# A change to a kernel

A Trainium2 kernel in Tile. Each change is traced through the code before it is run; then its result is given, and at the end why.

## The inputs

The reference program's inputs, by name, type and shape:

~~~text
L0_attn_a_x: float32 [2, 2048, 256]
L0_attn_a_gamma: float32 [256]
L0_attn_a_w_qkva: float32 [768, 256]
L0_attn_b_W_q: float32 [256, 1024]
L0_attn_b_W_k: float32 [256, 1024]
L0_attn_b_W_v: float32 [256, 1024]
L0_attn_b_W_o: float32 [1024, 256]
L0_ffn_W1: float32 [1024, 256]
L0_ffn_b1: float32 [1024]
L0_ffn_W2: float32 [256, 1024]
L0_ffn_b2: float32 [256]
~~~

## The kernel

This version passes the check below.

~~~python
from contextlib import ExitStack
import concourse.bass as bass
import concourse.tile as tile
from concourse import mybir
from concourse.masks import make_identity, make_upper_triangular
from concourse._compat import with_exitstack
FP = mybir.dt.float32
AF = mybir.ActivationFunctionType
ALU = mybir.AluOpType
AX = mybir.AxisListType
P = 128
B, T, D = 2, 2048, 256
ND = D // P
FF = 4 * D
NF = FF // P
H, DK = 16, 64
NPR = H * DK // P
NCH = B * T // P
CPB = T // P
BC = 4
BT = BC * P
NBLK = T // BT
CH = 64
HC = 2
HT = HC * P
LN_EPS = 1e-5
RMS_EPS = 1e-12
@with_exitstack
def kernel_body(
    ctx: ExitStack,
    tc: tile.TileContext,
    x: bass.AP,
    gamma: bass.AP,
    wqkva_t: bass.AP,
    w_q: bass.AP,
    w_k: bass.AP,
    w_v: bass.AP,
    w_o: bass.AP,
    w1_t: bass.AP,
    b1: bass.AP,
    w2_t: bass.AP,
    b2: bass.AP,
    out: bass.AP,
):
    nc = tc.nc
    xf = x.rearrange("b t d -> (b t) d")
    of = out.rearrange("b t d -> (b t) d")
    const = ctx.enter_context(tc.tile_pool(name="const", bufs=1))
    psum = ctx.enter_context(tc.tile_pool(name="psum", bufs=8, space=bass.MemoryType.PSUM))
    def bank(shape, name):
        return psum.tile(shape, FP, tag="ps", name=name)
    x_sb = const.tile([P, NCH, D], FP, name="x_sb")
    wqkva = const.tile([P, ND, 3 * D], FP, name="wqkva")
    gam = const.tile([P, ND], FP, name="gam")
    b1_sb = const.tile([P, NF], FP, name="b1_sb")
    b2_sb = const.tile([P, D], FP, name="b2_sb")
    w1 = const.tile([P, ND, FF], FP, name="w1")
    w2 = const.tile([P, NF, D], FP, name="w2")
    wq = const.tile([P, ND, H * DK], FP, name="wq")
    wk = const.tile([P, ND, H * DK], FP, name="wk")
    wv = const.tile([P, ND, H * DK], FP, name="wv")
    wo = const.tile([P, NPR, D], FP, name="wo")
    blocks = [b * CPB + k * BC for k in range(NBLK) for b in range(B)]
    def rows(ap, g0, n):
        return ap[g0 * P : (g0 + n) * P, :].rearrange("(c p) d -> p c d", p=P)
    for g0 in blocks:
        nc.sync.dma_start(out=x_sb[:, g0 : g0 + BC, :], in_=rows(xf, g0, BC))
    nc.gpsimd.dma_start(out=wqkva, in_=wqkva_t.rearrange("(c p) e -> p c e", p=P))
    nc.gpsimd.dma_start(out=gam, in_=gamma)
    nc.gpsimd.dma_start(out=w1, in_=w1_t.rearrange("(c p) e -> p c e", p=P))
    nc.gpsimd.dma_start(out=w2, in_=w2_t.rearrange("(c p) e -> p c e", p=P))
    nc.gpsimd.dma_start(out=b1_sb, in_=b1)
    nc.gpsimd.dma_start(out=b2_sb, in_=b2.partition_broadcast(P))
    for w_sb, w_in in ((wq, w_q), (wk, w_k), (wv, w_v), (wo, w_o)):
        nc.gpsimd.dma_start(out=w_sb, in_=w_in.rearrange("(c p) e -> p c e", p=P))
    ident = const.tile([P, P], FP, name="ident")
    make_identity(nc, ident)
    mask = const.tile([P, P], FP, name="mask")
    make_upper_triangular(nc, mask, val=1.0, diag=False)
    nc.gpsimd.affine_select(
        out=mask, in_=mask, compare_op=ALU.not_equal, fill=1.0, base=0,
        pattern=[[-1, P]], channel_multiplier=1,
    )
    mask2 = const.tile([P, CH], FP, name="mask2")
    for c in range(2):
        r = slice(c * CH, (c + 1) * CH)
        nc.gpsimd.tensor_copy(mask2[r, :], mask[r, r])
    ones = const.tile([P, P], FP, name="ones")
    nc.vector.memset(ones, 1.0)
    mhalf = const.tile([P, BC], FP, name="mhalf")
    nc.gpsimd.memset(mhalf, -0.5)
    def normed(pool, g0, n, rms=False):
        st = pool.tile([P, n, 6], FP, tag="st", name=f"st{g0}")
        mv = pool.tile([P, n, 2], FP, tag="mv", name=f"mv{g0}")
        rs = pool.tile([P, n], FP, tag="rs", name=f"rs{g0}")
        for c in range(n):
            nc.vector.bn_stats(st[:, c, :], x_sb[:, g0 + c, :])
            nc.vector.bn_aggr(mv[:, c, :], st[:, c, :])
        var = mv[:, :, 1]
        nc.gpsimd.tensor_scalar_add(rs, var, LN_EPS)
        nc.gpsimd.tensor_tensor(rs, rs, mhalf[:, :n], ALU.pow)
        if rms:
            ss = pool.tile([P, n], FP, tag="ss", name=f"ss{g0}")
            nc.gpsimd.tensor_tensor(ss, var, rs, ALU.mult)
            nc.gpsimd.tensor_tensor(ss, ss, rs, ALU.mult)
            nc.gpsimd.tensor_scalar(ss, ss, float(D), RMS_EPS * RMS_EPS, ALU.mult, ALU.max)
            nc.gpsimd.tensor_tensor(ss, ss, mhalf[:, :n], ALU.pow)
            nc.gpsimd.tensor_scalar_mul(ss, ss, float(D) ** 0.5)
            nc.gpsimd.tensor_tensor(rs, rs, ss, ALU.mult)
        xn = pool.tile([P, n, D], FP, tag="xn", name=f"xn{g0}")
        for c in range(n):
            nc.vector.tensor_scalar(
                xn[:, c, :], x_sb[:, g0 + c, :], mv[:, c, 0:1], rs[:, c : c + 1],
                ALU.subtract, ALU.mult,
            )
        xnT = pool.tile([P, ND, n * P], FP, tag="xnT", name=f"xnT{g0}")
        for d in range(ND):
            pt = bank([P, n * P], f"pt{g0}_{d}")
            for c in range(n):
                nc.tensor.transpose(
                    pt[:, c * P : (c + 1) * P], xn[:, c, d * P : (d + 1) * P], ident
                )
            if rms:
                nc.scalar.activation(xnT[:, d, :], pt, AF.Copy, scale=gam[:, d : d + 1])
            else:
                nc.scalar.copy(xnT[:, d, :], pt)
        return xnT
    def ternary(pool, w, name):
        wf = w.rearrange("p c e -> p (c e)")
        n = wf.shape[1]
        part = pool.tile([P, n // 64], FP, tag="part", name=f"part_{name}")
        nc.vector.tensor_reduce(
            part, wf.rearrange("p (a e) -> p a e", e=64), AX.X, ALU.add, apply_absolute_value=True
        )
        tot = pool.tile([P, 1], FP, tag="tot", name=f"tot_{name}")
        nc.vector.tensor_reduce(tot, part, AX.X, ALU.add)
        pm = bank([P, 1], f"pm_{name}")
        nc.tensor.matmul(pm, lhsT=ones, rhs=tot, start=True, stop=True)
        hs = pool.tile([P, 1], FP, tag="hs", name=f"hs_{name}")
        nc.vector.tensor_scalar(hs, pm, 1.0 / (P * n), 1e-8, ALU.mult, ALU.max)
        nc.vector.tensor_scalar_mul(hs, hs, 0.5)
        nhs = pool.tile([P, 1], FP, tag="nhs", name=f"nhs_{name}")
        nc.vector.tensor_scalar_mul(nhs, hs, -1.0)
        t = pool.tile([P, n], FP, tag="t", name=f"t_{name}")
        nc.vector.tensor_scalar(t, wf, hs, None, ALU.is_gt)
        nc.vector.scalar_tensor_tensor(t, wf, nhs, t, ALU.is_lt, ALU.subtract)
        nc.vector.tensor_tensor(t, wf, t, ALU.add)
        nc.vector.tensor_tensor(wf, wf, t, ALU.subtract)
    def scan_block(pool, g0, last):
        xnT = normed(pool, g0, BC, rms=True)
        for e in range(ND):
            ps = []
            for part in (2, 1, 0):
                pq = bank([P, BT], f"pq{g0}_{e}_{part}")
                col = part * D + e * P
                for d in range(ND):
                    nc.tensor.matmul(
                        pq, lhsT=wqkva[:, d, col : col + P], rhs=xnT[:, d, :],
                        start=(d == 0), stop=(d == ND - 1),
                    )
                ps.append(pq)
            pa, pkv, pq = ps
            a = pool.tile([P, BT], FP, tag="a", name=f"a{g0}_{e}")
            nc.scalar.activation(a, pa, AF.Sigmoid)
            sc = pool.tile([P, BT], FP, tag="sc", bufs=6, name=f"sc{g0}_{e}")
            before = last.get(e)
            nc.vector.tensor_tensor_scan(
                sc, a, pkv, 0.0 if before is None else before[:, BT - 1 : BT], ALU.mult, ALU.add
            )
            last[e] = sc
            y = pool.tile([P, BT], FP, tag="y", name=f"y{g0}_{e}")
            nc.vector.tensor_tensor(y, sc, pq, ALU.mult)
            py = bank([P, BC, P], f"py{g0}_{e}")
            for c in range(BC):
                nc.tensor.transpose(py[:, c, :], y[:, c * P : (c + 1) * P], ident)
            xs = x_sb[:, g0 : g0 + BC, e * P : (e + 1) * P]
            nc.vector.tensor_tensor(xs, xs, py, ALU.add)
    def ffn_block(pool, g0, store):
        xnT = normed(pool, g0, BC)
        hT = pool.tile([P, NF, BT], FP, tag="hT", name=f"hT{g0}")
        for f in range(NF):
            ph = bank([P, BT], f"ph{g0}_{f}")
            for d in range(ND):
                nc.tensor.matmul(
                    ph, lhsT=w1[:, d, f * P : (f + 1) * P], rhs=xnT[:, d, :],
                    start=(d == 0), stop=(d == ND - 1),
                )
            nc.scalar.activation(hT[:, f, :], ph, AF.Gelu, bias=b1_sb[:, f : f + 1])
        for c in range(0, BC, 2):
            po = bank([P, 2, D], f"po{g0}_{c}")
            for j in range(2):
                for f in range(NF):
                    nc.tensor.matmul(
                        po[:, j, :], lhsT=hT[:, f, (c + j) * P : (c + j + 1) * P], rhs=w2[:, f, :],
                        start=(f == 0), stop=(f == NF - 1),
                    )
            ob = pool.tile([P, 2, D], FP, tag="ob", name=f"ob{g0}_{c}")
            nc.vector.tensor_tensor(
                ob, po, b2_sb.unsqueeze(1).to_broadcast([P, 2, D]), ALU.add
            )
            xs = x_sb[:, g0 + c : g0 + c + 2, :]
            nc.gpsimd.tensor_tensor(xs, xs, ob, ALU.add)
        if store:
            nc.sync.dma_start(out=rows(of, g0, BC), in_=x_sb[:, g0 : g0 + BC, :])
    def attention(pool, state):
        halves = [slice(0, CH), slice(CH, P)]
        def feats(h, p):
            return slice(p * P + h * DK, p * P + (h + 1) * DK)
        steps = [(b, n) for n in range(CPB) for b in range(B)]
        d = [dict() for _ in steps]
        before = {}
        cur = {}
        def norm(s):
            b, n = steps[s]
            if n % HC == 0:
                cur[b] = normed(pool, b * CPB + n, HC)
            d[s]["xnT"] = cur[b]
            d[s]["o"] = (n % HC) * P
        def project_q(s):
            b, n = steps[s]
            if n % HC == 0:
                xnT = d[s]["xnT"]
                qT = pool.tile([P, NPR, HT], FP, tag="qT", bufs=2, name=f"qT{b}_{n}")
                for p0 in range(0, NPR, 2):
                    pq = bank([P, 2, HT], f"hq{b}_{n}_{p0}")
                    for j in range(2):
                        for e in range(ND):
                            nc.tensor.matmul(
                                pq[:, j, :], lhsT=wq[:, e, (p0 + j) * P : (p0 + j + 1) * P],
                                rhs=xnT[:, e, :], start=(e == 0), stop=(e == ND - 1),
                            )
                    nc.scalar.copy(qT[:, p0 : p0 + 2, :], pq)
                cur[b, "q"] = qT
            o = d[s]["o"]
            d[s]["qT"] = cur[b, "q"][:, :, o : o + P]
        def project(s, w, nm):
            b, n = steps[s]
            o = d[s]["o"]
            t = pool.tile([P, H * DK], FP, tag=nm, name=f"{nm}{b}_{n}")
            for h in range(2):
                pk = bank([P, 512], f"h{nm}{b}_{n}_{h}")
                for e in range(ND):
                    nc.tensor.matmul(
                        pk, lhsT=d[s]["xnT"][:, e, o : o + P], rhs=w[:, e, h * 512 : (h + 1) * 512],
                        start=(e == 0), stop=(e == ND - 1),
                    )
                nc.scalar.copy(t[:, h * 512 : (h + 1) * 512], pk)
            d[s][nm] = t
        def turned(src, s, nm):
            b, n = steps[s]
            t = pool.tile([P, NPR, P], FP, tag=nm, name=f"{nm}{b}_{n}")
            for g in range(2):
                pt = bank([P, 4, P], f"h{nm}{b}_{n}_{g}")
                for j in range(4):
                    nc.tensor.transpose(pt[:, j, :], src(4 * g + j), ident)
                nc.vector.tensor_copy(t[:, 4 * g : 4 * g + 4, :], pt)
            d[s][nm] = t
        mask8 = mask2.unsqueeze(1).to_broadcast([P, NPR, CH])
        def products(s, left, nm):
            b, n = steps[s]
            banks = [bank([P, NPR, CH], f"h{nm}{b}_{n}_{h}") for h in range(2)]
            for p in range(NPR):
                for c in range(2):
                    for h in range(2):
                        nc.tensor.matmul(
                            banks[h][halves[c], p, :], lhsT=d[s][left][halves[h], p, halves[c]],
                            rhs=d[s]["qT"][halves[h], p, halves[c]], start=True, stop=True,
                        )
            d[s][nm] = []
            for h in range(2):
                pm = pool.tile([P, NPR, CH], FP, tag=f"{nm}{h}", name=f"{nm}{b}_{n}_{h}")
                nc.vector.tensor_tensor(pm, banks[h], mask8, ALU.mult)
                d[s][nm].append(pm)
        def inter(s, sums, nm):
            b, n = steps[s]
            banks = [bank([P, NPR, CH], f"h{nm}{b}_{n}_{c}") for c in range(2)]
            for c in range(2):
                if d[s][sums][c] is None:
                    continue
                for p in range(NPR):
                    for h in range(2):
                        nc.tensor.matmul(
                            banks[c][halves[h], p, :], lhsT=d[s][sums][c][halves[h], p, :],
                            rhs=d[s]["qT"][halves[h], p, halves[c]],
                            start=(p == 0), stop=False, skip_group_check=True,
                        )
            d[s][nm + "b"] = banks
        def intra(s, sums, nat, pm, nm):
            b, n = steps[s]
            banks = d[s][nm + "b"]
            for p in range(NPR):
                for c in range(2):
                    for h in range(2):
                        nc.tensor.matmul(
                            banks[c][halves[h], p, :], lhsT=d[s][nat][halves[c], feats(h, p)],
                            rhs=d[s][pm][h][halves[c], p, :],
                            start=(d[s][sums][c] is None and p == 0), stop=True,
                            skip_group_check=True,
                        )
            t = pool.tile([P, NPR, P], FP, tag=nm, name=f"{nm}{b}_{n}")
            for c in range(2):
                nc.scalar.copy(t[:, :, halves[c]], banks[c])
            d[s][nm] = t
        def update(s, left, right, sums):
            b, n = steps[s]
            prev = before.get((b, sums))
            last = n == CPB - 1
            banks = [bank([P, NPR, DK], f"h{sums}{b}_{n}_{c}") for c in range(1 if last else 2)]
            for p in range(NPR):
                for c in range(len(banks)):
                    for h in range(2):
                        nc.tensor.matmul(
                            banks[c][halves[h], p, :], lhsT=d[s][left][halves[c], feats(h, p)],
                            rhs=d[s][right][halves[c], feats(h, p)], start=True, stop=True,
                        )
            d[s][sums] = [prev]
            for c in range(len(banks)):
                t = state.tile([P, NPR, DK], FP, tag=f"{sums}{b}", bufs=3, name=f"{sums}{b}_{n}_{c}")
                if prev is None:
                    nc.vector.tensor_copy(t, banks[c])
                else:
                    nc.vector.tensor_tensor(t, prev, banks[c], ALU.add)
                d[s][sums].append(t)
                prev = t
            before[b, sums] = prev
        def outward(s):
            b, n = steps[s]
            py = bank([P, D], f"hy{b}_{n}")
            for p in range(NPR):
                nc.tensor.matmul(
                    py, lhsT=d[s]["oT"][:, p, :], rhs=wo[:, p, :],
                    start=(p == 0), stop=(p == NPR - 1),
                )
            xs = x_sb[:, b * CPB + n, :]
            nc.vector.tensor_tensor(xs, xs, py, ALU.add)
        def keys(s):
            kN = d[s]["kN"]
            turned(lambda p: kN[:, p * P : (p + 1) * P], s, "kT")
        norm(0)
        norm(1)
        project(0, wk, "kN")
        project_q(0)
        project(0, wv, "vN")
        keys(0)
        update(0, "kN", "kN", "S")
        for s in range(len(steps) + 1):
            here, past, ahead = s < len(steps), s > 0, s + 1 < len(steps)
            if past:
                uN = d[s - 1]["uN"].rearrange("p a e -> p (a e)")
                d[s - 1]["uN"] = uN
                update(s - 1, "uN", "vN", "M")
            if here:
                inter(s, "S", "uT")
                products(s, "kT", "p1")
            if past:
                inter(s - 1, "M", "oT")
                products(s - 1, "uT", "p2")
            if s + 2 < len(steps):
                norm(s + 2)
            if ahead:
                project(s + 1, wk, "kN")
                project_q(s + 1)
            if here:
                intra(s, "S", "kN", "p1", "uT")
            if past:
                intra(s - 1, "M", "vN", "p2", "oT")
            if ahead:
                update(s + 1, "kN", "kN", "S")
            if ahead:
                project(s + 1, wv, "vN")
                keys(s + 1)
            if here:
                uT = d[s]["uT"]
                turned(lambda p: uT[:, p, :], s, "uN")
            if past:
                outward(s - 1)
                d[s - 1].clear()
    with tc.tile_pool(name="scan", bufs=2) as scan_pool, tc.tile_pool(name="ffn1", bufs=2) as ffn_pool:
        last = [{} for _ in range(B)]
        with tc.tile_pool(name="tern", bufs=2) as tern_pool:
            for i, g0 in enumerate(blocks):
                scan_block(scan_pool, g0, last[g0 // CPB])
                if i == 0:
                    ternary(tern_pool, w1, "w1")
                if i == 1:
                    ternary(tern_pool, w2, "w2")
        for g0 in blocks:
            ffn_block(ffn_pool, g0, store=False)
    with tc.tile_pool(name="attn", bufs=2) as attn_pool, tc.tile_pool(name="state", bufs=1) as state_pool:
        with tc.manual_schedule(engines={mybir.EngineType.PE}):
            attention(attn_pool, state_pool)
    with tc.tile_pool(name="ffn2", bufs=2) as ffn_pool:
        for g0 in blocks:
            ffn_block(ffn_pool, g0, store=True)
def kernel(**inputs):
    import numpy as _np
    import concourse.bacc as _bacc
    import concourse.tile as _tile
    from concourse import mybir as _mybir
    from concourse.bass_utils import run_bass_kernel_spmd as _run
    def given(name):
        return _np.asarray(inputs[name])
    laid_out = {
        "x": given("L0_attn_a_x"),
        "gamma": given("L0_attn_a_gamma").reshape(ND, P).T,
        "wqkva_t": given("L0_attn_a_w_qkva").T,
        "w_q": given("L0_attn_b_W_q"),
        "w_k": given("L0_attn_b_W_k"),
        "w_v": given("L0_attn_b_W_v"),
        "w_o": given("L0_attn_b_W_o"),
        "w1_t": given("L0_ffn_W1").T,
        "b1": given("L0_ffn_b1").reshape(NF, P).T,
        "w2_t": given("L0_ffn_W2").T,
        "b2": given("L0_ffn_b2"),
    }
    nc = _bacc.Bacc("TRN2", target_bir_lowering=False, num_devices=1)
    arrays, args = {}, []
    for name, a in laid_out.items():
        a = _np.ascontiguousarray(a)
        arrays[f"in_{name}_dram"] = a
        args.append(nc.dram_tensor(f"in_{name}_dram", a.shape, _mybir.dt.from_np(a.dtype), kind="ExternalInput").ap())
    out = nc.dram_tensor("out_0_dram", (B, T, D), _mybir.dt.float32, kind="ExternalOutput").ap()
    with _tile.TileContext(nc) as tc:
        kernel_body(tc, *args, out)
    r = _run(nc, [arrays], core_ids=[0])
    return r.results[0]["out_0_dram"]
~~~

## The check

Each version is built for the chip and then run in the instruction-level simulator with its race detector on. The run must end, and the outputs must be finite and agree with the reference within bounds. A version can fail by a data race, a semaphore race, a deadlock, NaN or inf, wrong values, a read of memory that it has not written, or a refusal by the build. The simulator fills memory that was never written with NaN and refuses most reads of bytes that still belong to an earlier tile. Tile gives a tile its slot at its first write; tiles of one tag take their slots in the order in which the code first writes them, while other ready work may be reordered; a deadlock over slots is found when the kernel is built. The race detector takes semaphore waits and drains, with what follows from them, as order. Queue order serves between TensorE's matmuls and transposes, except in the row-tile case below; on another engine it does not order a compute instruction's write after an earlier compute instruction's read, whatever the distance. It also counts as data races, when nothing orders them, two engines on one PSUM bank and 32-partition quadrant, reads included; two matmuls from different row tiles of one tiling mode into one bank and quadrant; and two Pool instructions in which different Q7 cores both read or both write the same 16 partitions, the cores being counted from each operand's start partition. A wait on an engine's compute instruction covers its earlier compute instructions. Most reads of SBUF or PSUM bytes last written under another tensor's name are refused, padding included.

## Change 1, to the kernel above

~~~diff
--- before.py
+++ after.py
@@ -1,4 +1,4 @@
-from contextlib import ExitStack
+from contextlib import ExitStack, contextmanager
 import concourse.bass as bass
 import concourse.tile as tile
 from concourse import mybir
@@ -22,7 +22,6 @@
 NBLK = T // BT
 CH = 64
 HC = 2
-HT = HC * P
 LN_EPS = 1e-5
 RMS_EPS = 1e-12
 @with_exitstack
@@ -46,9 +45,16 @@
     xf = x.rearrange("b t d -> (b t) d")
     of = out.rearrange("b t d -> (b t) d")
     const = ctx.enter_context(tc.tile_pool(name="const", bufs=1))
-    psum = ctx.enter_context(tc.tile_pool(name="psum", bufs=8, space=bass.MemoryType.PSUM))
-    def bank(shape, name):
-        return psum.tile(shape, FP, tag="ps", name=name)
+    banks_of = {}
+    def bank(shape, name, tag="ps"):
+        pool, bufs = banks_of[tag]
+        return pool.tile(shape, FP, tag=tag, bufs=bufs, name=name)
+    @contextmanager
+    def psum(name, **tags):
+        with tc.tile_pool(name=name, bufs=1, space=bass.MemoryType.PSUM) as pool:
+            banks_of.clear()
+            banks_of.update({tag: (pool, n) for tag, n in tags.items()})
+            yield
     x_sb = const.tile([P, NCH, D], FP, name="x_sb")
     wqkva = const.tile([P, ND, 3 * D], FP, name="wqkva")
     gam = const.tile([P, ND], FP, name="gam")
@@ -175,8 +181,9 @@
                 nc.tensor.transpose(py[:, c, :], y[:, c * P : (c + 1) * P], ident)
             xs = x_sb[:, g0 : g0 + BC, e * P : (e + 1) * P]
             nc.vector.tensor_tensor(xs, xs, py, ALU.add)
-    def ffn_block(pool, g0, store):
-        xnT = normed(pool, g0, BC)
+    def ffn_block(pool, g0, store, xnT=None):
+        if xnT is None:
+            xnT = normed(pool, g0, BC)
         hT = pool.tile([P, NF, BT], FP, tag="hT", name=f"hT{g0}")
         for f in range(NF):
             ph = bank([P, BT], f"ph{g0}_{f}")
@@ -202,7 +209,7 @@
             nc.gpsimd.tensor_tensor(xs, xs, ob, ALU.add)
         if store:
             nc.sync.dma_start(out=rows(of, g0, BC), in_=x_sb[:, g0 : g0 + BC, :])
-    def attention(pool, state):
+    def attention(pool, state, then):
         halves = [slice(0, CH), slice(CH, P)]
         def feats(h, p):
             return slice(p * P + h * DK, p * P + (h + 1) * DK)
@@ -214,41 +221,36 @@
             b, n = steps[s]
             if n % HC == 0:
                 cur[b] = normed(pool, b * CPB + n, HC)
-            d[s]["xnT"] = cur[b]
-            d[s]["o"] = (n % HC) * P
+            o = (n % HC) * P
+            d[s]["xnT"] = cur[b][:, :, o : o + P]
         def project_q(s):
             b, n = steps[s]
-            if n % HC == 0:
-                xnT = d[s]["xnT"]
-                qT = pool.tile([P, NPR, HT], FP, tag="qT", bufs=2, name=f"qT{b}_{n}")
-                for p0 in range(0, NPR, 2):
-                    pq = bank([P, 2, HT], f"hq{b}_{n}_{p0}")
-                    for j in range(2):
-                        for e in range(ND):
-                            nc.tensor.matmul(
-                                pq[:, j, :], lhsT=wq[:, e, (p0 + j) * P : (p0 + j + 1) * P],
-                                rhs=xnT[:, e, :], start=(e == 0), stop=(e == ND - 1),
-                            )
-                    nc.scalar.copy(qT[:, p0 : p0 + 2, :], pq)
-                cur[b, "q"] = qT
-            o = d[s]["o"]
-            d[s]["qT"] = cur[b, "q"][:, :, o : o + P]
+            t = pool.tile([P, NPR, P], FP, tag="qT", name=f"qT{b}_{n}")
+            for g in range(2):
+                pq = bank([P, 4, P], f"hq{b}_{n}_{g}")
+                for j in range(4):
+                    for e in range(ND):
+                        nc.tensor.matmul(
+                            pq[:, j, :], lhsT=wq[:, e, (4 * g + j) * P : (4 * g + j + 1) * P],
+                            rhs=d[s]["xnT"][:, e, :], start=(e == 0), stop=(e == ND - 1),
+                        )
+                nc.scalar.copy(t[:, 4 * g : 4 * g + 4, :], pq)
+            d[s]["qT"] = t
         def project(s, w, nm):
             b, n = steps[s]
-            o = d[s]["o"]
             t = pool.tile([P, H * DK], FP, tag=nm, name=f"{nm}{b}_{n}")
             for h in range(2):
                 pk = bank([P, 512], f"h{nm}{b}_{n}_{h}")
                 for e in range(ND):
                     nc.tensor.matmul(
-                        pk, lhsT=d[s]["xnT"][:, e, o : o + P], rhs=w[:, e, h * 512 : (h + 1) * 512],
+                        pk, lhsT=d[s]["xnT"][:, e, :], rhs=w[:, e, h * 512 : (h + 1) * 512],
                         start=(e == 0), stop=(e == ND - 1),
                     )
                 nc.scalar.copy(t[:, h * 512 : (h + 1) * 512], pk)
             d[s][nm] = t
         def turned(src, s, nm):
             b, n = steps[s]
-            t = pool.tile([P, NPR, P], FP, tag=nm, name=f"{nm}{b}_{n}")
+            t = pool.tile([P, NPR, P], FP, tag=nm, bufs=1, name=f"{nm}{b}_{n}")
             for g in range(2):
                 pt = bank([P, 4, P], f"h{nm}{b}_{n}_{g}")
                 for j in range(4):
@@ -268,19 +270,19 @@
                         )
             d[s][nm] = []
             for h in range(2):
-                pm = pool.tile([P, NPR, CH], FP, tag=f"{nm}{h}", name=f"{nm}{b}_{n}_{h}")
+                pm = pool.tile([P, NPR, CH], FP, tag=f"{nm}{h}", bufs=1, name=f"{nm}{b}_{n}_{h}")
                 nc.vector.tensor_tensor(pm, banks[h], mask8, ALU.mult)
                 d[s][nm].append(pm)
         def inter(s, sums, nm):
             b, n = steps[s]
-            banks = [bank([P, NPR, CH], f"h{nm}{b}_{n}_{c}") for c in range(2)]
-            for c in range(2):
-                if d[s][sums][c] is None:
-                    continue
-                for p in range(NPR):
+            banks = [bank([P, NPR, CH], f"h{nm}{b}_{n}_{c}", nm) for c in range(2)]
+            for p in range(NPR):
+                for c in range(2):
+                    if d[s][sums][c] is None:
+                        continue
                     for h in range(2):
                         nc.tensor.matmul(
-                            banks[c][halves[h], p, :], lhsT=d[s][sums][c][halves[h], p, :],
+                            banks[c][halves[h ^ c], p, :], lhsT=d[s][sums][c][halves[h], p, :],
                             rhs=d[s]["qT"][halves[h], p, halves[c]],
                             start=(p == 0), stop=False, skip_group_check=True,
                         )
@@ -292,14 +294,15 @@
                 for c in range(2):
                     for h in range(2):
                         nc.tensor.matmul(
-                            banks[c][halves[h], p, :], lhsT=d[s][nat][halves[c], feats(h, p)],
+                            banks[c][halves[h ^ c], p, :], lhsT=d[s][nat][halves[c], feats(h, p)],
                             rhs=d[s][pm][h][halves[c], p, :],
                             start=(d[s][sums][c] is None and p == 0), stop=True,
                             skip_group_check=True,
                         )
-            t = pool.tile([P, NPR, P], FP, tag=nm, name=f"{nm}{b}_{n}")
-            for c in range(2):
-                nc.scalar.copy(t[:, :, halves[c]], banks[c])
+            t = pool.tile([P, NPR, P], FP, tag=nm, bufs=1, name=f"{nm}{b}_{n}")
+            nc.scalar.copy(t[:, :, halves[0]], banks[0])
+            for h in range(2):
+                nc.scalar.copy(t[halves[h], :, halves[1]], banks[1][halves[h ^ 1], :, :])
             d[s][nm] = t
         def update(s, left, right, sums):
             b, n = steps[s]
@@ -340,42 +343,49 @@
         norm(1)
         project(0, wk, "kN")
         project_q(0)
+        keys(0)
         project(0, wv, "vN")
-        keys(0)
         update(0, "kN", "kN", "S")
         for s in range(len(steps) + 1):
             here, past, ahead = s < len(steps), s > 0, s + 1 < len(steps)
-            if past:
-                uN = d[s - 1]["uN"].rearrange("p a e -> p (a e)")
-                d[s - 1]["uN"] = uN
-                update(s - 1, "uN", "vN", "M")
             if here:
                 inter(s, "S", "uT")
                 products(s, "kT", "p1")
-            if past:
-                inter(s - 1, "M", "oT")
-                products(s - 1, "uT", "p2")
-            if s + 2 < len(steps):
-                norm(s + 2)
             if ahead:
                 project(s + 1, wk, "kN")
-                project_q(s + 1)
             if here:
                 intra(s, "S", "kN", "p1", "uT")
             if past:
                 intra(s - 1, "M", "vN", "p2", "oT")
             if ahead:
-                update(s + 1, "kN", "kN", "S")
-            if ahead:
                 project(s + 1, wv, "vN")
-                keys(s + 1)
             if here:
                 uT = d[s]["uT"]
                 turned(lambda p: uT[:, p, :], s, "uN")
+                d[s]["uN"] = d[s]["uN"].rearrange("p a e -> p (a e)")
+            if ahead:
+                update(s + 1, "kN", "kN", "S")
+            if here:
+                update(s, "uN", "vN", "M")
+            if s + 2 < len(steps):
+                norm(s + 2)
+            if s + 1 == len(steps):
+                then()
+            if ahead:
+                project_q(s + 1)
+            if here:
+                inter(s, "M", "oT")
+                products(s, "uT", "p2")
+            if ahead:
+                keys(s + 1)
             if past:
                 outward(s - 1)
                 d[s - 1].clear()
-    with tc.tile_pool(name="scan", bufs=2) as scan_pool, tc.tile_pool(name="ffn1", bufs=2) as ffn_pool:
+    with (
+        psum("psum1", ps=8),
+        tc.tile_pool(name="scan", bufs=2) as scan_pool,
+        tc.tile_pool(name="ffn1", bufs=2) as ffn_pool,
+    ):
         last = [{} for _ in range(B)]
         with tc.tile_pool(name="tern", bufs=2) as tern_pool:
             for i, g0 in enumerate(blocks):
@@ -386,12 +396,20 @@
                     ternary(tern_pool, w2, "w2")
         for g0 in blocks:
             ffn_block(ffn_pool, g0, store=False)
-    with tc.tile_pool(name="attn", bufs=2) as attn_pool, tc.tile_pool(name="state", bufs=1) as state_pool:
-        with tc.manual_schedule(engines={mybir.EngineType.PE}):
-            attention(attn_pool, state_pool)
-    with tc.tile_pool(name="ffn2", bufs=2) as ffn_pool:
-        for g0 in blocks:
-            ffn_block(ffn_pool, g0, store=True)
+    with tc.tile_pool(name="norm2", bufs=1) as norm_pool:
+        ready = []
+        def then():
+            ready.append(normed(norm_pool, blocks[0], BC))
+        with (
+            psum("psum2", ps=4, uT=2, oT=2),
+            tc.tile_pool(name="attn", bufs=2) as attn_pool,
+            tc.tile_pool(name="state", bufs=1) as state_pool,
+            tc.manual_schedule(engines={mybir.EngineType.PE}),
+        ):
+            attention(attn_pool, state_pool, then)
+        with psum("psum3", ps=8), tc.tile_pool(name="ffn2", bufs=2) as ffn_pool:
+            for i, g0 in enumerate(blocks):
+                ffn_block(ffn_pool, g0, store=True, xnT=ready[0] if i == 0 else None)
 def kernel(**inputs):
     import numpy as _np
     import concourse.bacc as _bacc
~~~

### Trace

1. Hunks in order.
 - Import of `contextmanager`; `HT` goes.
 - One PSUM pool (tag `ps`, 8 bufs) becomes a `psum(...)` context with per-tag counts.
 - `ffn_block` may take a ready `xnT`; `attention` takes `then`.
 - `norm` stores a 128-column slice; `project_q` runs per step into `qT` [P, 8, P]; `project` drops `o`.
 - SBUF tags `kT`, `uN`, `p1*`, `p2*`, `uT`, `oT` go to `bufs=1`.
 - `inter`/`intra`: own PSUM tags, p outermost in `inter`, output at `halves[h ^ c]`; the copies undo the swap.
 - The main loop is reordered.
 - Pools: `psum1`, `norm2`, `psum2`, `psum3`.

2. Names and pools. `HT` was used only in the old `project_q`. `bank` reads `banks_of[tag]`, filled on entry to each `psum(...)`; every call of `bank` (scan, ternary, ffn, attention, `then`) is inside one. Bank counts: psum1 8; psum2 4+2+2 = 8; psum3 8, and each closes before the next opens. `norm2` opens before `psum2` and closes after `psum3`, so nesting is a stack.

3. Does the head swap keep values right? `inter` for c=1, h=0: lhsT is `sums[1][0:64, p, :]`, rhs `qT[0:64, p, 64:128]`, output `banks[1][64:128, p, :]`. `intra` for c=1, h=0: lhsT `nat[64:128, feats(0,p)]`, rhs `p1[0][64:128, p, :]`, the same output half. The copy for h=0 is `t[0:64, :, 64:128]` from `banks[1][64:128]`: head 0, second token half. For h=1 it is the mirror. Bank 0 is unswapped and copied whole. All shapes are [64, 8, 64] or [128, 8, 64]. Values agree.

4. Is the shifted ScalarE copy legal? Input starts at partition 64 and output at 0 (or the reverse), 64 partitions each, fp32, PSUM read and SBUF write. The Trainium skill's SBUF page gives each operand its own start address and one channel count; its PSUM page lets ScalarE read PSUM. Nothing ties the two starts on this one-input instruction.

5. Row tiles in one bank and quadrant. In `inter`, bank 0 gets row tile 0 into half 0 and row tile 1 into half 1; bank 1 gets row 0 into half 1 and row 1 into half 0. Each bank-half sees one row tile. In `intra`, bank c gets only row tile c. Between the two, bank 0 half 1 changes from row 1 to row 0, and bank 1 half 1 from row 0 to row 1. Is that ordered by more than queue order? `products` is written right after `inter` for both uT/p1 and oT/p2. The first `intra` matmul reads `p1[0]`, made by VectorE after the p=7, c=1, h=0 product, which follows every `inter` matmul on TensorE. The wait on that covers the earlier ones. Ordered.

6. Accumulate flags. `inter` p=0 sets start per (c, h), clearing the bank over two quadrants; the two h of one bank use different quadrant pairs, so the p-outer loop clears nothing of the other group. p=1..7 land on clear bits and overwrite; `intra` adds. For n=0, c=0 the sum is None: `inter` skips, and `intra` p=0 starts for each h. The PSUM page's rule, first matmul in the bank and quadrant with first_mm, holds.

7. PSUM slots. Tag uT, s=0: `inter` first writes c=1, `intra` first writes c=0; two slots. s=1 (also n=0) writes c=1 in the next iteration, after both tiles' copies depend only on earlier matmuls. Middle, s=9: c=0 and c=1 in `inter`, both slots freed by `intra(8)` copies. Tag oT: `inter(s)` late in iteration s, `intra(s)` in iteration s+1 before `inter(s+1, "M")`. At s=0 the c=0 oT tile is first written in iteration 1's `intra`, before s=1's tiles. No third tile is ever needed early. Tag ps with 4: each group writes one or two tiles whose readers wait on no later matmul, provided their SBUF targets are free.

8. Are those SBUF targets free, with TensorE held to code order?
 - kT(s+1) written at the end of iteration s; kT(s) last read by `products(s,"kT")` at its start.
 - uN(s) read by `update(s,...,"M")` in the same iteration.
 - p1(s) read by `intra(s)` in iteration s; p2(s) by `intra(s)` in iteration s+1, before `products(s+1,"uT")`.
 - SBUF uT(s) read by `turned` and `products p2` in iteration s, rewritten in s+1.
 - SBUF oT(s-1) read by `outward(s-1)` ending iteration s.
 - qT, two slots: qT(s+1) needs qT(s-1), last read in iteration s-1.
 - kN(s+1) needs kN(s-1), last read by `intra(s-1,"S")` in iteration s-1.
 - vN(s+1) needs vN(s-1), last read by `intra(s-1,"M","vN")`, which precedes `project(s+1, wv)`.
 No wait points forward.

9. Attention `xnT`, two slots. `norm(4)` at iteration 2 takes the slot of batch 0, n=0..1; its last readers, the projections of step 2, including `project_q(2)`, are in iteration 1. `norm(5)` at iteration 3: the step 3 projections are in iteration 2. Closed.

10. State tags, three slots. `update(s+1,"S")` in iteration s has the previous same-batch step s-1, read by `inter(s-1)` in iteration s-1; live then is `prev` plus two new tiles. M likewise: `update(s)` after `inter(s-2,"M")`. At n=15 one tile is made, and `sums` = [prev, t0] serves c=0 and 1.

11. Data availability in the new order. `update(s,"uN","vN","M")` follows the `rearrange` of uN; vN(s) comes from iteration s-1 (or the prologue). `d[s]["M"]` exists before `inter(s,"M")`. At s=0, kT comes from `keys(0)`. `d[s-1].clear()` is after `outward(s-1)`; iteration s+1 reads only `d[s]` and `d[s+1]`. At s=31 `ahead` is false and `then()` runs; at s=32 only `intra(31,"M")` and `outward(31)` remain.

12. `then()`: normalises chunks 0..3 of `x_sb`. Their last write, `outward(6)`, is in iteration 7, long before iteration 31. Later `outward` writes touch chunks 15 and 31. Its tiles sit in `norm2`, alive until ffn block 0 reads `ready[0]` as [P, 2, 512], matching `blocks[0]` = 0. No stale input.

13. Space. Attention shrinks by one slot on several tags; `norm2` adds about 8 KiB. Const near 89 KiB plus attention with state near 80 KiB plus 8 stays near 177 KiB of about 208 KiB. The ffn2 phase is smaller. Fits.

14. Cross-engine PSUM. Copying bank 0 while TensorE still writes bank 1 touches different banks; the two half copies of bank 1 wait for its last matmul, and a new tile in that bank waits for both copies. No collision.

15. Weighing. No slot, order or value fault was found. The riskiest new access is `intra` writing `banks[c][halves[h ^ c], p, :]` from another row tile than `inter`; the line `rhs=d[s][pm][h][halves[c], p, :]` closes it by the wait through VectorE. Some small doubt is left on the partition-shifted copy and on the builder's handling of the pool handover. Forecast: it passes.

Verdict before the run: it passes the check (chance of passing: 87 in 100).

### Result

The version passed the check. It also gave the right result on a Trainium2 chip.

## Why change 1 passed

A near version deadlocked:

~~~text
DeadlockException: Deadlock detected!
Tile xnT16_1674 (needed by I-1678, InstTensorCopy from kernel.py::132) is waiting for a slot of tag 'xnT' of pool 'attn' (bufs=1); all of that tag's slots are held by xnT0_1653.
Tile xn18_3045 (needed by I-3046, InstTensorScalarPtr from kernel.py::118) is waiting for a slot of tag 'xn' of pool 'attn' (bufs=1); all of that tag's slots are held by xn2_2657.
Tile mv4_4159 (needed by I-4162, InstBNStatsAggregate from kernel.py::104) is waiting for a slot of tag 'mv' of pool 'attn' (bufs=1); all of that tag's slots are held by mv18_3037.
[cut]
~~~

From that version to this one:

~~~diff
--- before.py
+++ after.py
@@ -226,5 +226,5 @@
         def project_q(s):
             b, n = steps[s]
-            t = pool.tile([P, NPR, P], FP, tag="qT", bufs=2, name=f"qT{b}_{n}")
+            t = pool.tile([P, NPR, P], FP, tag="qT", name=f"qT{b}_{n}")
             for g in range(2):
                 pq = bank([P, 4, P], f"hq{b}_{n}_{g}")
@@ -239,5 +239,5 @@
         def project(s, w, nm):
             b, n = steps[s]
-            t = pool.tile([P, H * DK], FP, tag=nm, bufs=2, name=f"{nm}{b}_{n}")
+            t = pool.tile([P, H * DK], FP, tag=nm, name=f"{nm}{b}_{n}")
             for h in range(2):
                 pk = bank([P, 512], f"h{nm}{b}_{n}_{h}")
@@ -251,5 +251,5 @@
         def turned(src, s, nm):
             b, n = steps[s]
-            t = pool.tile([P, NPR, P], FP, tag=nm, name=f"{nm}{b}_{n}")
+            t = pool.tile([P, NPR, P], FP, tag=nm, bufs=1, name=f"{nm}{b}_{n}")
             for g in range(2):
                 pt = bank([P, 4, P], f"h{nm}{b}_{n}_{g}")
@@ -271,5 +271,5 @@
             d[s][nm] = []
             for h in range(2):
-                pm = pool.tile([P, NPR, CH], FP, tag=f"{nm}{h}", name=f"{nm}{b}_{n}_{h}")
+                pm = pool.tile([P, NPR, CH], FP, tag=f"{nm}{h}", bufs=1, name=f"{nm}{b}_{n}_{h}")
                 nc.vector.tensor_tensor(pm, banks[h], mask8, ALU.mult)
                 d[s][nm].append(pm)
@@ -300,5 +300,5 @@
                             skip_group_check=True,
                         )
-            t = pool.tile([P, NPR, P], FP, tag=nm, name=f"{nm}{b}_{n}")
+            t = pool.tile([P, NPR, P], FP, tag=nm, bufs=1, name=f"{nm}{b}_{n}")
             nc.scalar.copy(t[:, :, halves[0]], banks[0])
             for h in range(2):
@@ -403,5 +403,5 @@
         with (
             psum("psum2", ps=4, uT=2, oT=2),
-            tc.tile_pool(name="attn", bufs=1) as attn_pool,
+            tc.tile_pool(name="attn", bufs=2) as attn_pool,
             tc.tile_pool(name="state", bufs=1) as state_pool,
             tc.manual_schedule(engines={mybir.EngineType.PE}),
~~~

The easiest place to break was the slot count of the `xnT` tiles. `normed` gives `xnT`, `xn`, `st`, `mv` and `rs` no count of their own, so in attention they take the default of `tc.tile_pool(name="attn", bufs=2)`.

`norm(0)` and `norm(1)` are both written before any projection. `xnT0` serves steps 0 and 2, and `xnT16` serves steps 1 and 3, because `HC = 2` and `steps` alternates batches.

The near version had `bufs=1` on that pool. Its message says `xnT16_1674`, needed by I-1678, waits for a slot held by `xnT0_1653`. That slot comes free only after step 2's projections in iteration 1. `manual_schedule` keeps TensorE in code order, and `project(1, wk, "kN")`, which reads `xnT16`, stands earlier, in iteration 0. The message prints the slot wait; the rest of the cycle comes from the code. The `xn18_3045` and `mv4_4159` lines are likely later tiles stuck behind it.

With two slots the pair fits. `norm(4)` in iteration 2 follows `project_q(2)` in iteration 1, the last reader of `xnT0`; `norm(5)` in iteration 3 follows `project_q(3)` in iteration 2. The deciding rule is that a slot must not wait on a read standing, in TensorE's order, behind a read of the waiting tile.

The trace in hindsight. Step 9 decided it: two slots, with `norm(4)` and `norm(5)` after the last projections of the tiles they replace. It does not spell out the prologue, where both tiles are live at once. Step 15 instead ranks the row-tile change in `intra` as riskiest.

Step 11 is false in "iteration s+1 reads only `d[s]` and `d[s+1]`": `project(s + 1, ...)` there also reads `d[s+2]["xnT"]`. The clear of `d[s-1]` stays harmless.

The result settles both open doubts of step 15: the build accepted the pool handover, and the right result on the chip covers the partition-shifted ScalarE copy as used here.

To carry over. When a tile serves several steps and an engine is held to code order, count the tiles of its tag live at once, and check that each new tile's slot is freed by reads standing before the first read of that new tile on that engine.
